# A change to a kernel

A Trainium2 kernel in raw Bass. Each change is traced through the code before it is run; then its result is given, and at the end why.

## The inputs

The reference program's inputs, by name, type and shape:

~~~text
x: float32 [2, 512, 512]
ctx_1024: float32 [2, 1024, 256]
mask_BxS2_bf1: bool [2, 1024]
L0_attn_Wq: float32 [512, 2048]
L0_attn_Wk: float32 [512, 2048]
L0_attn_Wv: float32 [512, 2048]
L0_attn_Wo: float32 [2048, 512]
L0_xattn_Wq: float32 [512, 2048]
L0_xattn_Wk: float32 [256, 2048]
L0_xattn_Wv: float32 [256, 2048]
L0_xattn_Wo: float32 [2048, 512]
L0_xattn_gq: float32 [128]
L0_xattn_gk: float32 [128]
L0_ffn_gate_up_proj: float32 [4, 512, 1024]
L0_ffn_down_proj: float32 [4, 512, 512]
L1_attn_W_K: float32 [16, 128, 512]
L1_attn_W_Q: float32 [16, 128, 512]
L1_attn_W_V: float32 [16, 128, 512]
L1_attn_W_O: float32 [512, 2048]
L1_xattn_Wq: float32 [512, 2048]
L1_xattn_Wk: float32 [256, 1024]
L1_xattn_Wv: float32 [256, 1024]
L1_xattn_Wo: float32 [2048, 512]
L1_ffn_w_gate: float32 [1408, 512]
L1_ffn_w_up: float32 [1408, 512]
L1_ffn_w_down: float32 [512, 1408]
L1_ffn_up_reorder_index: int32 [512]
L1_ffn_down_reorder_index: int32 [1408]
~~~

## The kernel

This version passes the check below. Parts that the changes do not touch are left out, as marked.

~~~python
import numpy as np
import concourse.bass as bass
from concourse import mybir
from contextlib import ExitStack
F32, BF16, U8, I32 = mybir.dt.float32, mybir.dt.bfloat16, mybir.dt.uint8, mybir.dt.int32
ALU = mybir.AluOpType
ACT = mybir.ActivationFunctionType
AX = mybir.AxisListType
B, S, D, H, HD, SC, DC = 2, 512, 512, 16, 128, 1024, 256
P = 128
TOK = B * S
UNITS = B * H
QT = S // P
NT = TOK // P
XC, CC = D // P, DC // P
NEG = -1.0e30
EPS = 1e-5
ISQ = float(1.0 / np.sqrt(HD))
CREDIT = 8
LAG = 3
class Layer:
# ... lines 22 to 27 stand in the diff
        return 2 * (n // 4) + (n % 2 if self.gqa else n % 4 // 2)
    def batch(self, n):
        return n % 4 // 2 if self.gqa else n % 2
    def kvslot(self, n):
        return n // 2 % 2 if self.gqa else n % 2
    def new_kv(self, n):
        return not self.gqa or n % 2 == 0
    def jobs(self, n, qt):
        if not -1 <= n < UNITS - 1:
            return []
        if self.rms:
            plan = [[("K", 0)], [("KN", 0), ("K", 1)], [("KN", 1), ("Q", 0)], [("QN", 0), ("V", 0), ("V", 1)]]
        elif self.halves == 2:
            plan = [[("K", 0)], [("K", 1)], [("Q", 0)], [("V", 0), ("V", 1)]]
            if not self.new_kv(n + 1):
                plan = [[], [("Q", 0)], [], []]
        else:
            plan = [[("Q", 0)], [("K", 0)], [], [("V", 0)]]
        return plan[qt]
    def width(self, qt):
        return P * (qt + 1) if self.causal else self.kv
    def split_plan(self, n, qt):
        if n // 4 >= H // 2 - 1:
            return None, []
        if self.causal:
            if n % 4 in (1, 3):
                return n % 4 // 2, {2: [("kv", 0), ("kv", 1)], 3: [("q", 0), ("q", 1)]}.get(qt, [])
        elif n % 4 in (2, 3):
            j = n % 4 - 2
            if self.gqa and j == 1:
                return j, {0: [("q", 0)], 1: [("q", 1)]}.get(qt, [])
            return j, {0: [("kv", 0), ("q", 0)], 1: [("kv", 1)], 2: [("q", 1)]}.get(qt, [])
        return None, []
    def job_list(self, n):
        return [j for qt in range(QT) for j in self.jobs(n, qt)]
    def before(self, n, qt=0, kinds=("K", "KN", "Q", "QN", "V")):
        return (sum(j[0] in kinds for m in range(-1, n) for j in self.job_list(m))
                + sum(j[0] in kinds for q in range(qt) for j in self.jobs(n, q)))
LAYERS = [Layer("self0", S, XC, causal=True, rope=True), Layer("cross0", SC, CC, rms=True, unrolled=True),
          Layer("self1", S, XC, causal=True), Layer("cross1", SC, CC, gqa=True, masked=True)]
FFN_I, E = 512, 4
FI = 1408
IT = FI // P
STAGES = ["self0", "cross0", "ffn0", "self1", "cross1", "ffn1"]
FP8_MAX = 448.0
BY_ACT = ("K", "Q", "V")
def build(nc, a, out, kept):
    ctx = ExitStack()
    with ctx:
        def sb(name, shape, dt, where=ctx):
            return where.enter_context(nc.sbuf_tensor(name, shape, dt))
        sem = lambda name: ctx.enter_context(nc.semaphore(name))
        xf = sb("xf", [P, NT, D], F32)
        xT = [sb(f"xT_{s}", [P, XC, TOK], BF16) for s in ("hi", "lo")]
        cT = [sb(f"cT_{s}", [P, CC, B * SC], BF16) for s in ("hi", "lo")]
        oT = [sb(f"oT_{s}", [P, H, TOK], BF16) for s in ("hi", "lo")]
        raw_q = sb("raw_q", [P, 2, 512], F32)
        raw_kv = sb("raw_kv", [P, 2, 1024], F32)
        wq = [sb(f"wq_{s}", [P, 2, XC, HD], BF16) for s in ("hi", "lo")]
        wkv = [sb(f"wkv_{s}", [P, 2, 2 * XC * HD], BF16) for s in ("hi", "lo")]
        ident = sb("ident", [P, P], F32)
        idb = sb("idb", [P, P], BF16)
        causal_bias = sb("causal_bias", [P, 512], BF16)
        stat = sb("stat", [P, NT, 6], F32)
        mv = sb("mv", [P, NT, 2], F32)
        rstd = sb("rstd", [P, NT], F32)
        half_neg = sb("half_neg", [P, QT], F32)
        ones = sb("ones", [P, P], F32)
        idx = sb("idx", [P, IT], I32)
        q_max, q_inv, q_up, q_scale = (sb(x, [P, 48], F32) for x in ("q_max", "q_inv", "q_up", "q_scale"))
        nb = sb("nb", [P, 2], F32)
        rs = sb("rs", [P, 2], F32)
        ri = sb("ri", [P, 2], F32)
        ps = ctx.enter_context(nc.psum_tensor("ps", [P, 8, 512], F32))
        S_BANK, O_BANK, M_BANK = 0, 4, 6
        w_in = [sem("w_in0"), sem("w_in1")]
        x_in, const_in, const_ok = sem("x_in"), sem("const_in"), sem("const_ok")
        w_split = sem("w_split")
        pool_seq, dve_seq = sem("pool_seq"), sem("dve_seq")
        job_mm, job_hi, job_lo = sem("job_mm"), sem("job_hi"), sem("job_lo")
        sq_ok, k_log, k_norm, q_norm = sem("sq_ok"), sem("k_log"), sem("k_norm"), sem("q_norm")
# ... lines 109 to 115 stand in the diff
        w_hi, rope_mul, max_neg = sem("w_hi"), sem("rope_mul"), sem("max_neg")
        gu_in, d_in = [sem("gu_in0"), sem("gu_in1")], [sem("d_in0"), sem("d_in1")]
        gu_hi, d_hi, gate_lo, up_lo, d_lo = (sem(x) for x in ("gu_hi", "d_hi", "gate_lo", "up_lo", "d_lo"))
        gu_mm, silu_ok, prod_ok, inter_hi, inter_lo = (sem(x) for x in ("gu_mm", "silu_ok", "prod_ok", "inter_hi", "inter_lo"))
        idx_in, q_a, q_s, q_ok, s_kept, s_in, wt_in, row_y = (
            sem(x) for x in ("idx_in", "q_a", "q_s", "q_ok", "s_kept", "s_in", "wt_in", "row_y"))
        wd_in, q_kept = [sem("wd_in0"), sem("wd_in1")], [sem(f"q_kept{i}") for i in range(4)]
        x_amax, x_scaled, qx_ok, qx_mm, qx_T = (sem(x) for x in ("x_amax", "x_scaled", "qx_ok", "qx_mm", "qx_T"))
        t_amax, t_scaled, t_sum, qt_ok, qt_mm, qt_T = (sem(x) for x in ("t_amax", "t_scaled", "t_sum", "qt_ok", "qt_mm", "qt_T"))
        fg_mm, fu_mm, g_ok, u_ok, fs_ok, fy_ok = (sem(x) for x in ("fg_mm", "fu_mm", "g_ok", "u_ok", "fs_ok", "fy_ok"))
        idb_ok = sem("idb_ok")
        row_in = [sem(f"row_in{i}") for i in range(11)]
        by_name = {L.name: L for L in LAYERS}
        names = STAGES
        stages = [by_name.get(n) for n in names]
        ledger, c = [], dict(job=0, hi=0, lo=CREDIT, sq=0, nrm=0, rope=0, s=0, u=0, whi=0, split=0, win0=0, win1=0, ln=0, seq=0)
        for L in stages:
            if L is None:
                ledger.append(dict(c))
                c["ln"] += NT
                continue
            if L.name == "cross0":
                c["split"] += 4; c["whi"] += 4; c["win0"] += 32; c["win1"] += 32
            ledger.append(dict(c))
            c["job"] += L.before(UNITS + 1)
            c["hi"] += L.before(UNITS + 1, kinds=BY_ACT)
            c["lo"] += L.before(UNITS + 1)
            if L.rms:
                c["sq"] += L.before(UNITS + 1, kinds=("K", "Q"))
                c["nrm"] += L.before(UNITS + 1, kinds=("KN", "QN"))
            if L.rope:
                c["rope"] += L.before(UNITS + 1, kinds=("K", "Q"))
            c["s"] += UNITS * QT
            c["u"] += UNITS
            c["split"] += 2 * H
            c["whi"] += (3 * H // 2 if L.gqa else 2 * H) + H
            c["win0"] += 16 * (2 * H // 2) + 16 * (H // 2)
            c["win1"] += 16 * ((1 if L.gqa else 2) * H // 2) + 16 * (H // 2)
            c["ln"] += NT
        def units(engine, unit, L):
            if L.unrolled:
                for n in range(UNITS):
                    unit(n, None)
                return
            unit(0, None)
            with engine.Fori(0, 7) as it:
                for i in range(4):
                    unit(1 + i, it)
            for n in range(UNITS - 3, UNITS):
                unit(n, None)
        def at(f, n, it):
            return f(n) if it is None else it * (f(n + 4) - f(n)) + f(n)
        def behind(n, qt, k):
            return n + (qt - k) // QT, (qt - k) % QT
        def token_cols(li, t):
            b, e = t // 4, t % 4
            if stages[li] is not None and stages[li].causal:
# ... lines 173 to 175 left out
        for li, L in enumerate(stages):
# ... lines 177 to 205 left out
            if L is None:
# ... lines 207 to 213 left out
            if L.rope:
# ... lines 215 to 227 left out
            m["ph"] = sb(f"ph{li}", [P, 2, L.kv], BF16, s)
            m["pl"] = sb(f"pl{li}", [P, 2, L.kv], BF16, s)
            m["wo"] = [sb(f"wo{li}_{k}", [P, H, D], BF16, s) for k in hl]
            tail = [t[:, H // 2:, :].rearrange("p h n -> p (h n)") for t in m["wo"]]
            m["pT"] = [t[:, 0:QT * L.kt * P].rearrange("p (i k q) -> p i k q", i=QT, k=L.kt) for t in tail]
            if L.causal:
                m["wy"], m["wr"] = sb(f"wy{li}", [P, (6 if L.rope else 11) * D], F32, s), sb(f"wr{li}", [P, 4 * D], BF16, s)
# ... lines 235 to 266 left out
        def _(sp):
# ... lines 268 to 284 left out
            for li, L in enumerate(stages):
                if names[li] == "ffn0":
                    m = mem[li]
                    sp.wait_ge(o_mm, ledger[li]["u"])
                    for e in range(E):
                        if e == 1:
                            sp.wait_ge(y_mm, ledger[li]["ln"])
                        if e >= 2:
                            sp.wait_ge(gate_lo, e - 1)
                            sp.wait_ge(up_lo, e - 1)
                        sp.dma_start(m["raw_gu"][e % 2], a["gu"][e]).then_inc(gu_in[e % 2], 16)
                        if e >= 2:
                            sp.wait_ge(d_lo, e - 1)
                        sp.dma_start(m["raw_d"][e % 2], a["down"][e]).then_inc(d_in[e % 2], 16)
                    continue
                if names[li] == "ffn1":
                    continue
                c, base = ledger[li], ledger[li]["split"]
                if L.rope:
                    sp.dma_start(mem[li]["cos"][:, :], a["cos"]).then_inc(const_in, 16)
                    sp.dma_start(mem[li]["sin"][:, :], a["sin"]).then_inc(const_in, 16)
                if L.name == "cross0":
                    for k in range(4):
                        sp.wait_ge(w_split, base - 4 + k - 1)
                        sp.dma_start(raw_kv[:, k % 2, :], a["ctxT"][:, k, :]).then_inc(w_in[k % 2], 16)
                cols = 2 * L.chunks * HD
                def qkv(g, j, free):
                    if free is not None:
                        sp.wait_ge(w_split, free)
                    sp.dma_start(raw_q[:, j, :], a["wq" + L.name][bass.ds(2 * g + j, 1), :, :].rearrange("o p n -> p (o n)")).then_inc(w_in[j], 16)
                    if not L.gqa:
                        sp.dma_start(raw_kv[:, j, 0:cols], a["wkv" + L.name][bass.ds(2 * g + j, 1), :, :].rearrange("o p n -> p (o n)")).then_inc(w_in[j], 16)
                    elif j == 0:
                        sp.dma_start(raw_kv[:, j, 0:cols], a["wkv" + L.name][bass.ds(g, 1), :, :].rearrange("o p n -> p (o n)")).then_inc(w_in[j], 16)
                for j in range(2):
                    qkv(0, j, None if li == 0 else base + j - 1)
                if L.rms:
                    sp.wait_ge(ln_x, NT * li)
                    sp.dma_start(mem[li]["g"][:, :], a["gqk"]).then_inc(const_in, 16)
                if L.masked:
                    sp.wait_ge(ln_x, NT * li)
                    sp.dma_start(mem[li]["m8"][:, :, :], a["mask"].partition_broadcast(P)).then_inc(const_in, 16)
                    sp.wait_ge(q_a, len(ITEMS))
                    sp.dma_start(kept["s"].rearrange("(c p) -> p c", p=P), q_scale[:, 0:X_COL], allow_slow_non_contiguous=True).then_inc(s_kept, 16)
                def wo(h):
                    j = h % 2
                    sp.wait_ge(w_split, base + H + h - 1)
                    sp.dma_start(raw_q[:, j, :], a["wo" + L.name][h:h + 1, :, :].rearrange("o p n -> p (o n)")).then_inc(w_in[j], 16)
                def transposed(n, it, qt):
                    m, w = mem[li], L.width(qt)
                    count = lambda n: c["s"] + QT * n + qt + 1
                    if L.causal and qt == QT - 1 and n:
                        sp.wait_ge(o_mm, at(lambda n: c["u"] + n, n, it))
# ... lines 338 to 347 stand in the diff
                        sp.wait_ge(w_split, at(lambda n: base + 2 * (n // 4) + j + 1, n, it))
                        pair = at(lambda n: n // 4 + 1, n, it)
                        qkv(pair, j, None)
                    if n == UNITS - 3:
                        wo(0)
                        wo(1)
                    for qt in range(QT):
                        if n or qt:
                            transposed(*((n, it, qt - 1) if qt else (n - 1, it, QT - 1)))
                        k = QT * (n - UNITS + 3) + qt - 2
                        if 0 <= k < 6:
                            wo(k + 2)
                units(sp, unit, L)
                transposed(UNITS - 1, None, QT - 1)
                wo(8)
                wo(9)
                for k in EARLY.get(L.name, ()):
                    keep(k)
                if L.rms:
                    sp.wait_ge(o_mm, c["u"] + UNITS)
                    sp.wait_ge(p_lo, c["s"] + QT * UNITS)
                    load_down(11)
                    load_down(12)
                for h in range(10, H):
                    wo(h)
                    if L.rms and h in (11, 12):
                        keep(h)
                        load_down(h + 2)
                for k in LATER.get(L.name, ())[2 if L.rms else 0:]:
                    keep(k)
                if L.masked:
                    sp.wait_ge(job_mm, c["job"] + L.before(UNITS + 1))
                    for i in range(4):
                        sp.wait_ge(q_kept[i], 16 * sum(kept_slot(k) == i for k in range(len(ITEMS))))
                    for ch in range(2 * XC + IT):
                        sp.dma_start_transpose(*turned(ch)).then_inc(wt_in, 16)
                    sp.wait_ge(s_kept, 16)
                    sp.wait_ge(o_mm, c["u"] + UNITS)
                    sp.wait_ge(p_lo, c["s"] + QT * UNITS)
                    sp.dma_start(mem[names.index("ffn1")]["sB"][:, :], kept["s"].partition_broadcast(P)).then_inc(s_in, 16)
            sp.wait_ge(ln_x, NT * len(stages))
            sp.dma_start(out.rearrange("b (p e) d -> p b e d", e=4), xf[:, :, :]).then_inc(out_ok, 16)
            sp.wait_ge(out_ok, 16)
        @block.gpsimd
        def _(pool):
            nseq = [0]
            def own(ins):
# ... lines 395 to 452 left out
            for li, L in enumerate(stages):
# ... lines 454 to 459 left out
                if L is not None and L.rms:
                    pool.wait_ge(const_in, 48)
                    nc.gpsimd.tensor_tensor(m["gg"][:, :], m["g"][:, 0:1], m["g"][:, 1:2], ALU.mult).then_inc(const_ok, 1)
                if L is not None and L.masked:
# ... lines 464 to 494 left out
                def rope(n, it, qt, jobs):
                    for x, (kind, _) in enumerate(jobs):
# ... lines 497 to 503 left out
                        pool.wait_ge(rope_mul, at(lambda n: c["rope"] + 2 * (n + 1) + r + 1, n, it))
# ... lines 505 to 510 left out
                def unit(n, it):
                    for qt in range(QT):
                        if L.rope:
                            rope(n, it, qt, L.jobs(n, qt))
# ... lines 515 to 523 left out
                        k = QT * (n - UNITS + 3) + qt - 1
                        if 0 <= k < 8:
                            split_wo(k)
                for qt in range(QT):
                    if L.rope:
                        rope(-1, None, qt, L.jobs(-1, qt))
# ... lines 530 to 532 left out
                if L.causal:
                    pool.wait_ge(idx_in, 16)
                    for k in range(0, 11) if L.rope else range(15, 26):
                        gather(k)
                pool.wait_ge(o_mm, c["u"] + UNITS)
# ... lines 538 to 540 left out
                pieces = range(0) if following is None else range(0 if following.rms else 4, 6)
# ... lines 542 to 549 left out
        def _(act):
# ... lines 551 to 573 left out
            for li, L in enumerate(stages):
                c, m = ledger[li], mem[li]
                if L is not None and li:
# ... lines 577 to 635 left out
                def job_parts(n, it, qt, jobs):
                    b, u = L.batch(n + 1), n + 1
                    for x, (kind, half) in enumerate(jobs):
                        if kind not in BY_ACT:
                            continue
                        bank = ps[:, M_BANK + (L.before(n, qt) + x) % 2, :]
                        act.wait_ge(job_mm, at(lambda n: c["job"] + L.before(n, qt) + x + 1, n, it))
                        if kind == "V":
                            nc.scalar.activation(m["v"][0][:, L.kvslot(u), 4 * half:4 * half + 4, :], bank.rearrange("p (t d) -> p t d", d=HD), ACT.Copy).then_inc(job_hi, 1)
                        elif L.rope:
                            r = ("Q", "K").index(kind)
                            nc.scalar.activation(m["swap"][0:64, r, :], bank[64:128, :], ACT.Copy)
                            nc.scalar.activation(m["swap"][64:128, r, :], bank[0:64, :], ACT.Copy).then_inc(job_hi, 1)
                        else:
                            if L.rms:
                                nc.scalar.activation(m["sq"][:, :], bank, ACT.Square).then_inc(sq_ok, 1)
                            if kind == "Q":
                                nc.scalar.activation(m["q"][0][:, u % 2, :], bank, ACT.Copy).then_inc(job_hi, 1)
                            else:
                                o = m["k"][0][:, L.kvslot(u), half * 512:half * 512 + 512]
                                if L.rms:
                                    nc.scalar.activation(o, bank, ACT.Copy, scale=m["gg"][:, 0:1]).then_inc(job_hi, 1)
                                else:
                                    nc.scalar.activation(o, bank, ACT.Copy).then_inc(job_hi, 1)
                def key_norms(n, it, qt, jobs):
                    for x, (kind, half) in enumerate(jobs):
                        if (kind, half) == ("KN", 1):
                            act.wait_ge(job_lo, at(lambda n: c["lo"] + L.before(n, qt) + x + 1, n, it))
                            r = m["rk"][:, (n + 1) % 2, :]
                            nc.scalar.activation(r, r, ACT.Ln).then_inc(k_log, 1)
                            act.wait_ge(k_log, at(lambda n: n + 2, n, it))
                            nc.scalar.activation(r, r, ACT.Exp, scale=-0.5).then_inc(k_norm, 1)
                def rotated(n, it, qt, jobs):
                    for kind, _ in jobs:
                        if kind in ("K", "Q"):
                            r = ("Q", "K").index(kind)
                            act.wait_ge(rope_sum, at(lambda n: c["rope"] + 2 * (n + 1) + r + 1, n, it))
                            nc.scalar.activation(m[kind.lower()][0][:, (n + 1) % 2, :], m["rot"][:, r, :], ACT.Copy).then_inc(rope_hi, 1)
                def heads_out(n, it):
                    pb = L.batch(n)
                    act.wait_ge(o_mm, at(lambda n: c["u"] + n + 1, n, it))
                    o = oT[0][:, bass.ds(at(L.head, n, it), 1), pb * S:(pb + 1) * S]
                    src = ps[:, O_BANK + n % 2, :].rearrange("p (o n) -> p o n", o=1)
                    if L.masked:
                        nc.scalar.activation(o, src, ACT.Copy, scale=m["any"][:, pb:pb + 1]).then_inc(o_hi, 1)
                    else:
                        nc.scalar.activation(o, src, ACT.Copy).then_inc(o_hi, 1)
                def rounded(n, it, qt):
# ... lines 684 to 695 stand in the diff
                        if L.rms:
# ... lines 697 to 702 stand in the diff
                        if L.rope and qt > 0:
                            rotated(n, it, qt - 1, L.jobs(n, qt - 1))
                        if L.rms:
                            key_norms(n, it, qt, L.jobs(n, qt))
                if L.rms:
                    act.wait_ge(const_ok, 5)
                if L.masked:
                    act.wait_ge(const_ok, 7)
                for qt in range(QT):
                    job_parts(-1, None, qt, L.jobs(-1, qt))
                    if L.rope:
                        rotated(-1, None, qt, L.jobs(-1, qt))
# ... lines 715 to 721 stand in the diff
                    scaled_weights(k)
                heads_out(UNITS - 1, None)
                for k in LATER.get(L.name, ()):
                    scaled_weights(k)
                if stages[li + 1] is None and names[li + 1] == "ffn1":
                    for t in range(NT):
                        scaled_x(mem[li + 1], t)
                        if t >= 4:
                            turned_x(mem[li + 1], t - 4)
                else:
                    for t in range(NT):
                        x_part(li + 1, NT * (li + 1) + t, t, t)
        @block.vector
        def _(dve):
            nseq = [0]
            def own(ins):
                nseq[0] += 1
                ins.then_inc(dve_seq, 1)
                dve.wait_ge(dve_seq, nseq[0])
            dve.sem_inc(job_lo, CREDIT)
            dve.sem_inc(s_max, CREDIT)
            dve.sem_inc(o_lo, CREDIT)
            def x_part(li, n, t, bank):
                dve.wait_ge(x_hi, n + 1)
                sl = token_cols(li, t)
                nc.vector.tensor_tensor(xT[1][:, :, sl], ps[:, bank, :].rearrange("p (c n) -> p c n", c=XC), xT[0][:, :, sl], ALU.subtract).then_inc(x_lo, 1)
            for t in range(NT):
                x_part(0, t, t, t)
            def quantise(k):
                (kind, i), y = ITEMS[k], item_buffers(k)[0]
                if kind == "gu":
                    dve.wait_ge(row_in[local(k)], 16 * (1 if k < 11 or local(k) >= 11 else 2))
                else:
                    dve.wait_ge(wd_in[i % 2], 16 * (i // 2 + 1))
                scales(column(k), y).then_inc(q_a, 1)
            def round_item(k):
                y, M, q = item_buffers(k)
                dve.wait_ge(q_s, k + 1)
                steps(M)
                own(nc.vector.scalar_tensor_tensor(out=y, in0=M, scalar=HALF_UP, in1=y, op0=ALU.max, op1=ALU.add))
                if local(k) >= (1 if ITEMS[k][0] == "d" else 4):
                    dve.wait_ge(q_kept[kept_slot(k)], kept_count(k))
                nc.vector.scalar_tensor_tensor(out=q, in0=M, scalar=HALF_UP, in1=y, op0=ALU.max, op1=ALU.subtract, reverse1=True).then_inc(q_ok, 1)
            def quantise_run(ks):
                for k in ks:
                    if k == ks[0]:
                        quantise(k)
# ... lines 769 to 787 left out
            for li, L in enumerate(stages):
# ... lines 789 to 886 left out
                def job_parts(n, it, qt, jobs, kinds=("K", "KN", "Q", "QN", "V")):
                    u = n + 1
                    for x, (kind, half) in enumerate(jobs):
# ... lines 890 to 904 left out
                        elif L.rope:
# ... lines 906 to 908 left out
                            nc.vector.tensor_tensor(m["q"][1][:, u % 2, :], bank, m["q"][0][:, u % 2, :], ALU.subtract).then_inc(job_lo, 1)
                        else:
                            o, hi = (m["k"][k][:, L.kvslot(u), half * 512:half * 512 + 512] for k in (1, 0))
                            if L.rms:
                                nc.vector.scalar_tensor_tensor(out=o, in0=bank, scalar=m["gg"][:, 0:1], in1=hi, op0=ALU.mult, op1=ALU.subtract).then_inc(job_lo, 1)
                            else:
                                nc.vector.tensor_tensor(o, bank, hi, ALU.subtract).then_inc(job_lo, 1)
                def rotated(n, it, qt, jobs):
                    for kind, _ in jobs:
                        if kind in ("K", "Q"):
                            r = ("Q", "K").index(kind)
                            dve.wait_ge(rope_hi, at(lambda n: c["rope"] + 2 * (n + 1) + r + 1, n, it))
                            o, hi = (m[kind.lower()][k][:, (n + 1) % 2, :] for k in (1, 0))
                            nc.vector.tensor_tensor(o, m["rot"][:, r, :], hi, ALU.subtract).then_inc(rope_lo, 1)
                def heads_out(n, it):
                    pb = L.batch(n)
                    dve.wait_ge(o_hi, at(lambda n: c["u"] + n + 1, n, it))
                    o, hi = (oT[k][:, bass.ds(at(L.head, n, it), 1), pb * S:(pb + 1) * S] for k in (1, 0))
                    src = ps[:, O_BANK + n % 2, :].rearrange("p (o n) -> p o n", o=1)
                    if L.masked:
                        nc.vector.scalar_tensor_tensor(out=o, in0=src, scalar=m["any"][:, pb:pb + 1], in1=hi, op0=ALU.mult, op1=ALU.subtract).then_inc(o_lo, 1)
                    else:
                        nc.vector.tensor_tensor(o, src, hi, ALU.subtract).then_inc(o_lo, 1)
                def scores(n, it, qt):
                    w = L.width(qt)
                    dve.wait_ge(s_mm, at(lambda n: c["s"] + QT * n + qt + 1, n, it))
                    if behind(n, qt, 2)[0] >= 0:
                        dve.wait_ge(p_lo, at(lambda n: c["s"] + QT * n + qt - 1, n, it))
                    if L.rms and qt == 0:
                        dve.wait_ge(k_norm, at(lambda n: n + 1, n, it))
                        dve.wait_ge(q_norm, at(lambda n: n + 1, n, it))
                    dve.nop(nofuse=True)
                    bank = ps[:, S_BANK + 2 * (qt % 2):S_BANK + 2 * (qt % 2) + L.halves, :].rearrange("p a n -> p (a n)")[:, 0:w]
                    kw = dict(out=m["p"][:, qt % 2, 0:w], in0=bank, scalar=3.0e38, op1=ALU.min, accum_out=nb[:, qt % 2:qt % 2 + 1])
                    if L.rms:
                        kw.update(scalar=-3.0e38, op1=ALU.max, accum_out=m["mx"][:, qt % 2:qt % 2 + 1])
                    if L.causal:
                        ins = nc.vector.tensor_tensor_reduce(in1=causal_bias[:, 512 - w:512], scale=-ISQ, op0=ALU.add, **kw)
                    elif L.masked:
                        ins = nc.vector.tensor_tensor_reduce(in1=m["mb"][:, L.batch(n), :], scale=-ISQ, op0=ALU.add, **kw)
                    else:
                        ins = nc.vector.tensor_tensor_reduce(in1=m["rk"][:, n % 2, :], scale=m["nq"][:, n % 2, qt:qt + 1], op0=ALU.mult, **kw)
                    ins.then_inc(s_max, 1)
                def inverse(n, it, qt):
                    dve.wait_ge(p_exp, at(lambda n: c["s"] + QT * n + qt + 1, n, it))
                    nc.vector.reciprocal(ri[:, qt % 2:qt % 2 + 1], rs[:, qt % 2:qt % 2 + 1]).then_inc(r_inv, 1)
                def remainder(n, it, qt):
# ... lines 956 to 962 stand in the diff
                                                   in1=m["ph"][:, qt % 2, 0:w], op0=ALU.mult, op1=ALU.subtract).then_inc(p_lo, 1)
# ... lines 964 to 975 stand in the diff
                        if L.rope and qt > 0:
                            rotated(n, it, qt - 1, L.jobs(n, qt - 1))
                if L.rope:
                    dve.wait_ge(const_in, 32)
                    dve.wait_ge(const_ok, 2)
                if L.rms:
                    dve.wait_ge(const_ok, 5)
                if L.masked:
                    dve.wait_ge(const_in, 64)
                    nc.vector.tensor_reduce(m["any"][:, :], m["m8"][:, :, :], AX.X, ALU.max).then_inc(const_ok, 1)
                    dve.wait_ge(const_ok, 7)
                for qt in range(QT):
                    job_parts(-1, None, qt, L.jobs(-1, qt))
# ... lines 989 to 995 stand in the diff
                quantise_run(LATER.get(L.name, ()))
                last_attention = names[li + 1] == "ffn1"
                for k in range(NT + 3):
                    if k < NT:
                        residual(k)
                    if 0 <= k - 1 < NT:
                        normalise(k - 1)
                        if last_attention:
                            dve.wait_ge(ln_x, c["ln"] + k)
                            scales(X_COL + k - 1, xf[:, k - 1, :]).then_inc(x_amax, 1)
                    if 0 <= k - 2 < NT and last_attention:
                        round_x(mem[li + 1], k - 2)
                    if 0 <= k - 3 < NT and not last_attention:
                        x_part(li + 1, NT * (li + 1) + k - 3, k - 3, k - 3)
        @block.tensor
        def _(pe):
            def three(o, l, r, first, last):
                nc.tensor.matmul(o, l(0), r(0), start=first, stop=False)
                nc.tensor.matmul(o, l(0), r(1), start=False, stop=False)
                return nc.tensor.matmul(o, l(1), r(0), start=False, stop=last)
            def turn_x(t, bank):
                for ch in range(XC):
                    last = nc.tensor.transpose(ps[:, bank, ch * P:ch * P + P], xf[:, t, ch * P:ch * P + P], ident[:, :])
                last.then_inc(x_mm, 1)
            def turn_qx(done, m, t):
                bank = t if t < 4 else 6 + t % 2
                pe.wait_ge(qx_ok, t + 1)
                pe.wait_ge(ln_var, done)
                if t >= 6:
                    pe.wait_ge(qx_T, t - 1)
                for ch in range(XC):
                    last = nc.tensor.transpose(ps[:, bank, :].bitcast(BF16)[:, ch * P:ch * P + P], m["xQ"][:, t % 2, ch * P:ch * P + P], idb[:, :])
                last.then_inc(qx_mm, 1)
            pe.wait_ge(const_ok, 4)
            pe.wait_ge(x_in, 16)
            for t in range(NT):
                turn_x(t, t)
            for li, L in enumerate(stages):
                c, m = ledger[li], mem[li]
                if names[li] == "ffn0":
                    pe.wait_ge(x_lo, c["ln"] + NT)
                    n = TOK // E
                    for e in range(E + 2):
                        if e < E:
                            pe.wait_ge(gate_lo, e + 1)
                            pe.wait_ge(up_lo, e + 1)
                            for i in range(4):
# ... lines 1043 to 1093 left out
                    turn_qx(c["ln"], m, 4)
                    turn_qx(c["ln"], m, 5)
                    product(0, 1)
                    product(1, 1)
                    turn_qx(c["ln"], m, 6)
                    turn_qx(c["ln"], m, 7)
                    for t in range(NT):
                        if t + 2 < NT:
                            product(0, t + 2)
                            product(1, t + 2)
                        turn_rows(t)
                        pe.wait_ge(qt_T, t + 1)
                        for i in range(IT):
                            last = nc.tensor.matmul(ps[:, 7, :], m["qtT"][:, t % 2, i, :], m["wdT"][i], start=i == 0, stop=i == IT - 1)
                        last.then_inc(y_mm, 1)
                    continue
                src = xT if L.chunks == XC else cT
                def job(n, it, qt, x, kind, half):
                    b, u = L.batch(n + 1), n + 1
                    bank = ps[:, M_BANK + (L.before(n, qt) + x) % 2, :]
                    pe.wait_ge(job_lo, at(lambda n: c["lo"] + L.before(n, qt) + x - 1, n, it))
                    if kind in ("Q", "K", "V"):
                        pe.wait_ge(w_split, at(lambda n: c["split"] + L.head(n + 1) + 1, n, it))
                    j = L.head(u) % 2
                    w = lambda part, seg, ch: wkv[part][:, j if not L.gqa else 0, (seg * L.chunks + ch) * HD:(seg * L.chunks + ch + 1) * HD]
                    span = S if L.chunks == XC else SC
                    if kind == "Q":
                        for ch in range(XC):
                            last = three(bank, lambda k: wq[k][:, j, ch, :], lambda k: xT[k][:, ch, b * S:(b + 1) * S], ch == 0, ch == XC - 1)
                    elif kind == "K":
                        o = b * span + half * 512
                        for ch in range(L.chunks):
                            last = three(bank, lambda k: w(k, 0, ch), lambda k: src[k][:, ch, o:o + 512], ch == 0, ch == L.chunks - 1)
                    elif kind == "V":
                        for t in range(4):
                            o = b * span + half * 512 + t * P
                            for ch in range(L.chunks):
                                last = three(bank[:, t * P:t * P + P], lambda k: src[k][:, ch, o:o + P], lambda k: w(k, 1, ch), ch == 0, ch == L.chunks - 1)
                    elif kind == "KN":
                        pe.wait_ge(sq_ok, at(lambda n: c["sq"] + 3 * (n + 1) + half + 1, n, it))
                        last = nc.tensor.matmul(bank, ones[:, :], m["sq"][:, :], start=True, stop=True)
                    elif kind == "QN":
                        pe.wait_ge(sq_ok, at(lambda n: c["sq"] + 3 * (n + 1) + 3, n, it))
                        for q in range(QT):
                            last = nc.tensor.matmul(bank[:, q:q + 1], m["sq"][:, q * P:q * P + P], ones[:, 0:1], start=True, stop=True)
                    last.then_inc(job_mm, 1)
                def weigh(n, it, qt):
# ... lines 1141 to 1147 stand in the diff
                    if qt == QT - 1:
                        last.then_inc(o_mm, 1)
                def unit(n, it):
                    for qt in range(QT):
                        if qt == 0:
                            pe.wait_ge(job_lo, at(lambda n: c["lo"] + L.before(n - 1, QT - 1), n, it))
                            if L.rope:
                                pe.wait_ge(rope_lo, at(lambda n: c["rope"] + 2 * (n + 1), n, it))
                        pe.wait_ge(s_max, at(lambda n: CREDIT + c["s"] + QT * n + qt - 1, n, it))
                        for half in range(L.halves):
                            w = P * (qt + 1) if L.causal else 512
                            last = three(ps[:, S_BANK + 2 * (qt % 2) + half, 0:w], lambda k: m["q"][k][:, n % 2, qt * P:qt * P + P],
                                         lambda k: m["k"][k][:, L.kvslot(n), half * 512:half * 512 + w], True, True)
                        last.then_inc(s_mm, 1)
                        if L.causal and qt == QT - 1 and n:
                            weigh(n - 1, it, QT - 1)
                        for x, (kind, half) in enumerate(L.jobs(n, qt)):
                            job(n, it, qt, x, kind, half)
                        bn, bq = behind(n, qt, LAG)
                        if bn >= 0 and not (L.causal and bq == QT - 1):
                            weigh(bn, it, bq)
                pe.wait_ge(x_lo, c["ln"] + NT)
                for qt in range(QT):
                    for x, (kind, half) in enumerate(L.jobs(-1, qt)):
                        job(-1, None, qt, x, kind, half)
                units(pe, unit, L)
                def project(t, h, first, last):
                    return three(ps[:, t, :], lambda k: oT[k][:, h, token_cols(li, t)], lambda k: m["wo"][k][:, h, :], first, last)
                pe.wait_ge(s_max, CREDIT + c["s"] + QT * UNITS)
                for h in range(8):
                    pe.wait_ge(w_split, c["split"] + H + h + 1)
                    for t in range(4):
                        project(t, h, h == 0, False)
                for qt in range(QT - LAG, QT):
                    weigh(UNITS - 1, None, qt)
                pe.wait_ge(job_lo, c["lo"] + L.before(UNITS + 1))
                for h in range(8):
                    for t in (6, 7):
                        project(t, h, h == 0, False)
                pe.wait_ge(o_lo, CREDIT + c["u"] + UNITS)
                for h in range(8):
                    for t in (4, 5):
                        project(t, h, h == 0, False)
                pe.wait_ge(w_split, c["split"] + 2 * H)
                for t in range(NT + 2):
                    if t < NT:
                        for h in range(8, H):
# ... lines 1195 to 1203 left out
def kernel(**inputs):
# ... lines 1205 to 1208 left out
    def heads(w, chunks, perm=None):
        w = _np.asarray(w).reshape(chunks, P, -1, HD)
        if perm is not None:
# ... lines 1212 to 1255 left out
~~~

## The check

Each version is built for the chip and then run in the instruction-level simulator with its race detector on. The run must end, and the outputs must be finite and agree with the reference within bounds. A version can fail by a data race, a semaphore race, a deadlock, NaN or inf, wrong values, a read of memory that it has not written, or a refusal by the build. The simulator fills memory that was never written with NaN and refuses most reads of bytes that still belong to an earlier tile. The race detector takes semaphore waits and drains, with what follows from them, as order. Queue order serves between TensorE's matmuls and transposes, except in the row-tile case below; on another engine it does not order a compute instruction's write after an earlier compute instruction's read, whatever the distance. It also counts as data races, when nothing orders them, two engines on one PSUM bank and 32-partition quadrant, reads included; two matmuls from different row tiles of one tiling mode into one bank and quadrant; and two Pool instructions in which different Q7 cores both read or both write the same 16 partitions, the cores being counted from each operand's start partition. A wait on an engine's compute instruction covers its earlier compute instructions. Most reads of SBUF or PSUM bytes last written under another tensor's name are refused, padding included.

## Change 1, to the kernel above

~~~diff
--- before.py
+++ after.py
@@ -22,6 +22,7 @@
     def __init__(self, name, kv, chunks, causal=False, rope=False, rms=False, gqa=False, masked=False, unrolled=False):
         self.name, self.kv, self.chunks = name, kv, chunks
         self.causal, self.rope, self.rms, self.gqa, self.masked, self.unrolled = causal, rope, rms, gqa, masked, unrolled
+        self.prompt = causal and not rope
         self.halves = kv // 512
         self.kt = kv // P
     def head(self, n):
@@ -109,7 +110,7 @@
         rope_sum, rope_hi, rope_lo = sem("rope_sum"), sem("rope_hi"), sem("rope_lo")
         s_mm, s_max, p_exp, r_inv, p_norm = sem("s_mm"), sem("s_max"), sem("p_exp"), sem("r_inv"), sem("p_norm")
         p_lo, o_mm, o_hi, o_lo = sem("p_lo"), sem("o_mm"), sem("o_hi"), sem("o_lo")
-        tr_in = [sem(f"tr_in{i}") for i in range(QT)]
+        tr_hi, tr_lo = [sem(f"tr_hi{i}") for i in range(QT)], [sem(f"tr_lo{i}") for i in range(QT)]
         y_mm, y_add, ln_var, ln_rstd, ln_x = sem("y_mm"), sem("y_add"), sem("ln_var"), sem("ln_rstd"), sem("ln_x")
         x_mm, x_hi, x_lo = sem("x_mm"), sem("x_hi"), sem("x_lo")
         out_ok = sem("out_ok")
@@ -338,10 +339,10 @@
                         sp.nop(nofuse=True)
                     sp.wait_ge(p_norm, at(count, n, it))
                     sp.nop(nofuse=True)
-                    sp.dma_start_transpose(m["pT"][0][:, qt, 0:w // P, :], m["ph"][:, qt % 2, 0:w]).then_inc(tr_in[qt], 16)
+                    sp.dma_start_transpose(m["pT"][0][:, qt, 0:w // P, :], m["ph"][:, qt % 2, 0:w]).then_inc(tr_hi[qt], 16)
                     sp.wait_ge(p_lo, at(count, n, it))
                     sp.nop(nofuse=True)
-                    sp.dma_start_transpose(m["pT"][1][:, qt, 0:w // P, :], m["pl"][:, qt % 2, 0:w]).then_inc(tr_in[qt], 16)
+                    sp.dma_start_transpose(m["pT"][1][:, qt, 0:w // P, :], m["pl"][:, qt % 2, 0:w]).then_inc(tr_lo[qt], 16)
                 def unit(n, it):
                     if n % 4 in (1, 2) and n // 4 < H // 2 - 1:
                         j = n % 4 - 1
@@ -684,12 +685,12 @@
                     w = L.width(qt)
                     bn, bq = behind(n, qt, 2)
                     if bn >= 0:
-                        act.wait_ge(tr_in[bq], at(lambda n: 32 * (c["u"] + behind(n, qt, 2)[0] + 1), n, it))
+                        act.wait_ge(tr_hi[bq], at(lambda n: 16 * (c["u"] + behind(n, qt, 2)[0] + 1), n, it))
                     act.wait_ge(r_inv, at(lambda n: c["s"] + QT * n + qt + 1, n, it))
                     nc.scalar.activation(m["ph"][:, qt % 2, 0:w], m["p"][:, qt % 2, 0:w], ACT.Copy, scale=ri[:, qt % 2:qt % 2 + 1]).then_inc(p_norm, 1)
                 def unit(n, it):
                     for qt in range(QT):
-                        if n or qt:
+                        if (n or qt) and not L.prompt:
                             rounded(*((n, it, qt - 1) if qt else (n - 1, it, QT - 1)))
                         act.wait_ge(s_max, at(lambda n: CREDIT + c["s"] + QT * n + qt + 1, n, it))
                         prob = m["p"][:, qt % 2, 0:L.width(qt)]
@@ -697,6 +698,8 @@
                             nc.scalar.activation(nb[:, qt % 2:qt % 2 + 1], m["mx"][:, qt % 2:qt % 2 + 1], ACT.Copy, scale=-1.0).then_inc(max_neg, 1)
                             act.wait_ge(max_neg, at(lambda n: QT * n + qt + 1, n, it))
                         nc.scalar.activation(prob, prob, ACT.Exp, scale=1.0 if L.rms else -1.0, bias=nb[:, qt % 2:qt % 2 + 1], accum_out=rs[:, qt % 2:qt % 2 + 1]).then_inc(p_exp, 1)
+                        if L.prompt:
+                            rounded(n, it, qt)
                         job_parts(n, it, qt, L.jobs(n, qt))
                         if qt == QT - 1 and n:
                             heads_out(n - 1, it)
@@ -715,7 +718,8 @@
                     if L.rms:
                         key_norms(-1, None, qt, L.jobs(-1, qt))
                 units(act, unit, L)
-                rounded(UNITS - 1, None, QT - 1)
+                if not L.prompt:
+                    rounded(UNITS - 1, None, QT - 1)
                 if L.name in EARLY:
                     act.wait_ge(p_lo, c["s"] + QT * UNITS)
                 for k in EARLY.get(L.name, ()):
@@ -956,7 +960,7 @@
                     w = L.width(qt)
                     bn, bq = behind(n, qt, 2)
                     if bn >= 0:
-                        dve.wait_ge(tr_in[bq], at(lambda n: 32 * (c["u"] + behind(n, qt, 2)[0] + 1), n, it))
+                        dve.wait_ge(tr_lo[bq], at(lambda n: 16 * (c["u"] + behind(n, qt, 2)[0] + 1), n, it))
                     dve.wait_ge(p_norm, at(lambda n: c["s"] + QT * n + qt + 1, n, it))
                     dve.nop(nofuse=True)
                     nc.vector.scalar_tensor_tensor(out=m["pl"][:, qt % 2, 0:w], in0=m["p"][:, qt % 2, 0:w], scalar=ri[:, qt % 2:qt % 2 + 1],
@@ -964,12 +968,14 @@
                 def unit(n, it):
                     for qt in range(QT):
                         prior = (n, it, qt - 1) if qt else (n - 1, it, QT - 1)
-                        if n or qt:
+                        if (n or qt) and not L.prompt:
                             inverse(*prior)
                         scores(n, it, qt)
                         job_parts(n, it, qt, L.jobs(n, qt), ("QN",))
                         if n or qt:
                             remainder(*prior)
+                        if L.prompt:
+                            inverse(n, it, qt)
                         job_parts(n, it, qt, L.jobs(n, qt), ("K", "KN", "Q", "V"))
                         if qt == QT - 1 and n:
                             heads_out(n - 1, it)
@@ -989,7 +995,8 @@
                     if L.rope:
                         rotated(-1, None, qt, L.jobs(-1, qt))
                 units(dve, unit, L)
-                inverse(UNITS - 1, None, QT - 1)
+                if not L.prompt:
+                    inverse(UNITS - 1, None, QT - 1)
                 remainder(UNITS - 1, None, QT - 1)
                 quantise_run(EARLY.get(L.name, ()))
                 heads_out(UNITS - 1, None)
@@ -1141,7 +1148,8 @@
                     if qt == 0:
                         pe.wait_ge(job_lo, at(lambda n: c["lo"] + L.before(n), n, it))
                         pe.wait_ge(o_lo, at(lambda n: CREDIT + c["u"] + n - 1, n, it))
-                    pe.wait_ge(tr_in[qt], at(lambda n: 32 * (c["u"] + n + 1), n, it))
+                    pe.wait_ge(tr_hi[qt], at(lambda n: 16 * (c["u"] + n + 1), n, it))
+                    pe.wait_ge(tr_lo[qt], at(lambda n: 16 * (c["u"] + n + 1), n, it))
                     v, blocks = L.kvslot(n), L.width(qt) // P
                     for kt in range(blocks):
                         last = three(ps[:, O_BANK + n % 2, qt * P:qt * P + P], lambda k: m["v"][k][:, v, kt, :], lambda k: m["pT"][k][:, qt, kt, :], kt == 0, kt == blocks - 1)
~~~

### Trace

1. Hunks in order.
 - `Layer.__init__`: `self.prompt = causal and not rope`, true only for self1.
 - Semaphores: four `tr_in` become four `tr_hi` and four `tr_lo`.
 - SP `transposed`: the `ph` transpose increments `tr_hi[qt]`, the `pl` transpose `tr_lo[qt]`, 16 each.
 - ACT `rounded`: its guard on `ph` becomes `tr_hi[bq]` at 16 per unit. For prompt, `rounded` moves from the next step to right after the Exp of its own step, and the trailing call is dropped.
 - DVE `remainder`: its guard on `pl` becomes `tr_lo[bq]`. For prompt, `inverse(n, it, qt)` moves after `remainder(*prior)`, and the trailing call is dropped.
 - PE `weigh`: one wait becomes two, on `tr_hi[qt]` and `tr_lo[qt]`.

2. Counts. Each (unit, qt) adds 16 to one `tr_hi` and one `tr_lo`. After unit n of a stage, `tr_hi[qt]` is 16*(c["u"]+n+1), which is what `weigh` waits for. First trips: `rounded(0,0)` and `rounded(0,1)` have bn = -1 and skip the wait. `rounded(0,2)` has (bn,bq) = (0,0) and waits for 16*(u+1). In the loop, n=1, qt=0 gives (0,2): 16*(u+1), with a slope of 64 per trip over four units. Last: `rounded(31,3)` waits for `tr_hi[1]` at 16*(u+32). In self1 u is 64, so that is 1536. The FFN stages add nothing to u and issue nothing through `transposed`. Constants and counts agree.

3. Can two DMAs be in flight on one of the new semaphores, so that a wait is met by mixed increments? The Trainium skill's DMA page warns that a shared semaphore can reach its count through a later DMA's early completions. The hi transpose of (n+1,0) follows `sp.wait_ge(p_norm, ...)` for (n+1,0). ACT reaches that `rounded` only after `rounded(n,2)`, which waited for `tr_hi[0]` of unit n in full. The lo transpose of (n+1,0) follows p_lo(n+1,0), behind `remainder(n,2)`, which waited for `tr_lo[0]` of unit n. Other qt shift the same way; for qt=3, `rounded(n+1,1)` is the link. Each semaphore has one DMA at a time.

4. Is `ph` now overwritten while DVE still reads it? The old wait for 32 included the lo transpose, which follows p_lo, so it proved that `remainder` had finished reading `ph`. The new wait proves only the hi transpose. Take `rounded(n,2)` writing ph[0], last read by `remainder(n,0)`. It also waits for r_inv(n,2). On DVE `inverse(n,2)` comes after `scores(n,2)`, which executed `dve.wait_ge(p_lo, ... QT * n + qt - 1 ...)`, the completion of `remainder(n,0)`. This holds for prompt and for the other layers, since in both `inverse(n,qt)` follows `scores(n,qt)`. The guard `behind(n, qt, 2)[0] >= 0` skips the same trips in both functions. The dropped half of the wait is therefore supplied by r_inv.

5. `pl`: `remainder(n,qt)` writes pl[qt%2], last read by the lo transpose of (n,qt-2). `tr_lo[bq]` at its full count proves that read done, so the hi half is not needed. Its read of `ph` stands behind p_norm(n,qt).

6. Prompt, the small tensors. `inverse(n,qt)` writes ri[qt%2], last read by `rounded(n,qt-2)` and `remainder(n,qt-2)`. The second was waited for through p_lo in `scores(n,qt)`; the first through p_norm in that `remainder`. The adjacent `remainder(n,qt-1)` uses the other column. `remainder(n,qt)` reads `ri` after p_norm(n,qt), which follows r_inv(n,qt), so the DVE read-after-write goes through semaphores.
 The Exp of (n,qt) writes rs[qt%2], read two steps earlier by `inverse(n,qt-2)`; ACT waited for that r_inv inside `rounded(n,qt-2)`.
 `rounded(n,qt)` now directly follows the Exp that writes the `p` it reads. Queue order alone would not serve, but its r_inv wait stands behind DVE's p_exp wait, hence behind that Exp's completion.
 `scores(n,qt+2)` rewrites `p` after p_lo(n,qt), which is behind p_norm(n,qt). Both readers are covered.

7. `pT`: does the earlier `rounded` let a transpose overwrite a block that PE still reads? pT[0] of n-1 is read by `weigh(n-1,0)` at PE step (n-1,3), before the scores of (n,0). The chain s_mm(n,0), s_max, p_exp, r_inv, p_norm then reaches SP. `weigh(n-1,1)` ends step (n,0), before s_mm(n,1); `weigh(n-1,2)` ends step (n,1), before s_mm(n,2). `weigh(n-1,3)` sits in step (n,3) after s_mm, and SP has `sp.wait_ge(o_mm, ...)` at u+n for qt=3. Moving `rounded` does not shorten any of these chains below s_mm of its own step.

8. Is there a cycle in the prompt order? Step s:
 - DVE: `scores(s)`, `remainder(s-1)`, `inverse(s)`, job parts.
 - ACT: Exp(s), `rounded(s)`, job parts.
 - SP: `transposed(s-1)`.
 - PE: scores(s), jobs, `weigh(s-3)`, with the qt=3 block of unit n-1 at (n,3).
 `inverse(s)` needs Exp(s), which needs only `scores(s)`. `remainder(s-1)` needs p_norm(s-1), given in ACT's previous step, and tr_lo(s-3), whose inputs are p_lo(s-3) from DVE step s-2. `rounded(s)` needs tr_hi(s-2). SP issues that after the lo transpose of s-3, which needs p_lo(s-3). DVE's job parts need job_hi, which follows `rounded(s)`, whose r_inv DVE gave before its job parts. No edge returns.
 The tight case is qt=3: the transposes of (n,3) wait for o_mm at u+n, which PE gives at (n,3) before the jobs. They are first needed by `rounded(n+1,1)`. PE there needs tr of (n-1,3), whose o_mm came at (n-1,3). That closes.

9. SP's other waits. `qkv` at n=5 waits w_split base+3, planned for Pool at unit 1, and n=6 base+4, planned for unit 3. `wo(k+2)` waits for `split_wo(k)`, which Pool runs one step earlier. Pool's own waits inside `unit` are left out, so its further dependences cannot be checked on the page.

10. Tail of self1. ACT has already done `rounded(31,3)` in its last unit, and DVE `inverse(31,3)`; the dropped calls match, so r_inv and p_norm still reach 4*32 increments. `remainder(31,3)` remains and waits for p_norm(31,3) and tr_lo(31,1). ACT's later p_lo wait is met by it. `heads_out(31)` waits for o_mm, behind `weigh(31,3)`, which waited for both halves. The other three layers keep their trailing calls.

11. PE `weigh` reads `m["pT"][0]` and `m["pT"][1]` after both waits. The operands are unchanged. The printed semaphores come to about a hundred, below the 256 on the core that the Trainium skill's overview gives, of which some are reserved. No printed line names `tr_in` any longer; left-out lines could not be inspected.

12. First stage memory: the ph[0] write of self1 precedes Exp(0,1), but follows r_inv(0,0), behind s_mm(0,0) and PE's `pe.wait_ge(x_lo, c["ln"] + NT)`, which follows the end of ffn0. `p` is written in that layer even earlier.

13. Weighing. No fault was found. The riskiest access is ACT's write of `ph` under the halved wait, closed by r_inv behind the p_lo wait in `scores`. Arithmetic is unchanged. The remaining doubt lies in the unprinted Pool lines and in slot aliasing. The forecast is a pass.

Verdict before the run: it passes the check (chance of passing: 88 in 100).

### Result

The version failed with a data race.

~~~text
RaceCondition: Single-core race (core 0)
WRITE(wo3_hi) without proper synchronization with prior op READ(wo3_hi) which is PE instruction #11915, but this WRITE is only synchronized with PE instructions through #11912. The current op is SDMA packets on HWDGE queue of SP (qSPDynamicHW) engines 0,1,2,3,4,5,6,7,8,9,10,11,12,13,14,15 (#692 on engine 0).
Prior Instruction I-21654 :  PE Matmult out=[dt.float32@ps_set+2944:[[4096, 128], [1, 128]]] in=[dt.bfloat16@wo3_hi_set+5632:[[8192, 128], [1, 128]], dt.bfloat16@v3_lo_set+512:[[1024, 128], [1, 128]]] start_tensor_calc=False stop_tensor_calc=False tile_size=(128, 128) tile_position=(0, 0) 
Current Instruction I-1347 :  SP DmaTransposeAnt out=[dt.bfloat16@wo3_hi_set+5632:[[8192, 128], [128, 4], [1, 128]]] in=[dt.bfloat16@ph3_set+512:[[1024, 128], [1, 512]]] tile_src_rows=16 tile_src_cols=128  update:S[tr_hi3]+=16
~~~

## Trying a fix

The current op is SP's hi transpose at qt 3: wo3_hi+5632 is 4096+3*512, block 3 of pT[0]. The prior read is the third matmul of `weigh(n-1, 3)`; ps+2944 is bank 5, so n-1 is odd. PE #11910 to #11912 fit the three score matmuls of (n,3), #11913 to #11915 the first three of `weigh`. `transposed` should wait for o_mm, but unit(1, it) calls `transposed(0, it, 3)`, and `and n` tests the template number: on later trips units 4, 8, ... 28 skip the wait. Formerly `rounded(n,3)` came after `heads_out(n-1)`, whose o_mm wait covered this through p_norm. The change's early `rounded` removed that. The repair must supply o_mm at u+n for these units, best in SP's own guard. The other printed `and n` tests stand in `unit`, where looped n is 1 to 4.

~~~diff
--- before.py
+++ after.py
@@ -335,5 +335,5 @@
                     m, w = mem[li], L.width(qt)
                     count = lambda n: c["s"] + QT * n + qt + 1
-                    if L.causal and qt == QT - 1 and n:
+                    if L.causal and qt == QT - 1:
                         sp.wait_ge(o_mm, at(lambda n: c["u"] + n, n, it))
                         sp.nop(nofuse=True)
~~~

The wait now becomes c["u"] + 4*it for unit 4*it, so `weigh` of the previous unit has completed before block 3 is rewritten. On the first trip it asks for c["u"], already reached, or 0 in self0. PE gives the later counts at (n,3) from transposes issued a unit earlier, as for the other units, so no cycle appears. Blocks 0 to 2 stay behind s_mm. Left-out Pool lines and a second hidden race are the remaining risk. Chance of passing: 90 in 100.

The patched version passed the check.

The pass confirms that the missing `o_mm` wait was the fault, in the simulator, as the patched version was not run on a chip. The patch cures it and keeps the change. In self0 the wait is redundant, because p_norm still carries that order there. The cause's "units 4, 8, ... 28 skip the wait" is false: the last is 24, as `unit(29, None)` transposes unit 28 with n = 28. An `o_mm` wait before ACT's early `rounded` at qt 3 would also serve, untested.

## Why change 1 failed

The Trainium skill's overview page gives the rule: engines synchronise only through semaphores, so SP's write of `pT` needs a chain back to PE's last read. The lo transpose still has one, because DVE's `heads_out(n-1)` waits for o_hi, behind ACT's `o_mm` wait, and comes before `remainder(n,3)`. A chip could overwrite unit n-1's block of `pT` before PE reads it (not run).

The trace in hindsight. Step 7 went wrong. It closed qt=3 with "SP has `sp.wait_ge(o_mm, ...)` at u+n for qt=3" and dropped the last term of the printed guard, `and n`. It had itself noted that `weigh(n-1,3)` sits in step (n,3) after s_mm, so that wait was the only remaining order for the hi block.

Writing out the arguments of SP's calls, template by template from `unit(1 + i, it)`, would have shown the 0 that the guard tests.

Step 8 repeated the claim that the transposes of (n,3) wait for `o_mm`. No step noted what the old place of `rounded`, after `heads_out`, had ordered. Step 13 therefore wrongly ranked the `ph` write as riskiest. The counts in step 2 recount correctly.

To carry over. When work moves earlier past a wait on its own engine, list what that wait ordered downstream, and evaluate each remaining guard with the loop's template index: a Python test such as `and n` drops the wait on every trip whose template is 0.
